# A change to a kernel

A Trainium2 kernel in Tile for eight cores. Each change is traced through the code before it is run; then its result is given, and at the end why.

## The inputs

From the reference program:

~~~python
kernel_name = 'mk_decoder_postln_d1_seqx_r8_79df36'
~~~

The reference program's inputs, by name, type and shape, before any split over the cores:

~~~text
x: bfloat16 [1, 1024, 128]
ctx_1024: bfloat16 [1, 6404, 128]
L0_attn_Wu: bfloat16 [128, 128]
L0_attn_bu: bfloat16 [128]
L0_attn_Wv: bfloat16 [128, 128]
L0_attn_bv: bfloat16 [128]
L0_attn_W1: bfloat16 [64, 64]
L0_attn_b1: bfloat16 [64]
L0_attn_W2: bfloat16 [64, 64]
L0_attn_b2: bfloat16 [64]
L0_attn_W3: bfloat16 [64, 128]
L0_attn_b3: bfloat16 [128]
L0_attn_Wo: bfloat16 [128, 128]
L0_attn_bo: bfloat16 [128]
L0_xattn_ln_l_w: bfloat16 [128]
L0_xattn_ln_l_b: bfloat16 [128]
L0_xattn_ln_c_w: bfloat16 [128]
L0_xattn_ln_c_b: bfloat16 [128]
L0_xattn_Wq: bfloat16 [128, 1024]
L0_xattn_Wkv: bfloat16 [128, 2048]
L0_xattn_Wo: bfloat16 [1024, 128]
L0_xattn_bo: bfloat16 [128]
L0_ffn_Wr: bfloat16 [8, 128]
L0_ffn_We: bfloat16 [8, 128, 128]
~~~

## The kernel

This version passes the check below. Parts that the changes do not touch are left out, as marked.

~~~python
import math
import ml_dtypes
import numpy as np
import concourse.bass as bass
import concourse.tile as tile
from concourse import mybir
from concourse.kernels.custom_comms.mesh import tile_mesh_einops_device
BF = mybir.dt.bfloat16
F32 = mybir.dt.float32
ACT = mybir.ActivationFunctionType
ALU = mybir.AluOpType
AX = mybir.AxisListType
ENG = mybir.EngineType
C8 = ("core_a", "core_b", "hbm")
GROUPS = [list(range(8))]
EPS = 1e-5
CAP = 385
E11 = float(np.exp(11.0))
EM11 = float(np.exp(-11.0))
RA, RB = 104, 96
def input_shard_spec():
    return {
        "L0_attn_Wu": (None, C8),
        "L0_attn_bu": (C8,),
        "L0_attn_Wv": (None, C8),
        "L0_attn_bv": (C8,),
        "L0_attn_W3": (None, C8),
        "L0_attn_b3": (C8,),
# ... lines 29 to 31 left out
def _tables():
    bf = ml_dtypes.bfloat16
    L, E = 1024, 64
    pos = np.arange(L, dtype=np.float64)[:, None]
    div = np.exp(np.arange(0, E, 2, dtype=np.float64) * -(math.log(10000.0) / E))
    pe = np.zeros((L, E))
    pe[:, 0::2] = np.sin(pos * div)
    pe[:, 1::2] = np.cos(pos * div)
    peT = pe.T.astype(np.float32)
    hi = peT.astype(bf)
    lo = (peT - hi.astype(np.float32)).astype(bf)
    pe_hl = np.concatenate([hi, lo], 0)
    th = np.pi * (2 * np.arange(128) + 1) / 256.0
    r = np.arange(128)
    t = np.arange(256)
    fwd = np.concatenate([np.cos(np.outer(r, th)), -np.sin(np.outer(r, th))], 1)
    inv = np.concatenate([np.cos(np.outer(th, t)), -np.sin(np.outer(th, t))], 1) / 128.0
    eye = np.eye(128)
    cen = eye - 1.0 / 128
    up = np.triu(np.ones((128, 128)), 1)
    sel = np.tile(np.eye(16), (8, 1))
    sel2 = np.zeros((128, 12))
    sel2[:24] = np.tile(np.eye(12), (2, 1))
    dec = np.exp(-0.01 * (np.arange(8)[None, :] * 128 + np.arange(128)[:, None])).astype(np.float32)
    ca = np.concatenate([eye, fwd], 1).astype(np.float32).astype(bf)
    cb = np.concatenate([inv, cen, up, sel, sel2], 1).astype(np.float32).astype(bf)
    return pe_hl, ca, cb, dec
def kernel(tc, ins, outs):
    nc = tc.nc
    out = outs[0]
    pe_np, ca_np, cb_np, dec_np = _tables()
    pe_d = nc.inline_tensor(pe_np, name="tab_pe")
    ca_d = nc.inline_tensor(ca_np, name="tab_ca")
    cb_d = nc.inline_tensor(cb_np, name="tab_cb")
    dec_d = nc.inline_tensor(dec_np, name="tab_dec")
    pid = nc.partition_id()
# ... lines 68 to 74 stand in the diff
        tc.psum_pool(name="psM", bufs=2) as psM,
        tc.manual_schedule(engines={ENG.PE, ENG.Activation, ENG.DVE}),
    ):
        def bank():
            return psM.tile([128, 512], F32, name="m", tag="m")
        def bankb():
            return psM.tile([128, 1024], BF, name="mb", tag="m")
        def sbank():
            return psS.tile([128, 2, 512], F32, name="S", tag="S")
        mm = nc.tensor.matmul
        V, A = nc.vector, nc.scalar
        pe = cp.tile([128, 1024], BF, name="pe")
        ca = cp.tile([128, 384], BF, name="ca")
        cb = cp.tile([128, 796], BF, name="cb")
        x_nat = cp.tile([128, 8, 128], BF, name="x_nat")
        cxa = cp.tile([RA, 4, 128], BF, name="cxa")
        cxb = cp.tile([RB, 4, 128], BF, name="cxb")
        cxt = cp.tile([4, 128], BF, name="cxt")
# ... lines 93 to 100 stand in the diff
        wkv = cp.tile([128, 2, 128], BF, name="wkv")
        wo2 = cp.tile([128, 128], BF, name="wo2")
        wr_n = cp.tile([8, 128], BF, name="wr_n")
        we = cp.tile([128, 8, 128], BF, name="we")
# ... lines 105 to 129 stand in the diff
        nc.sync.dma_start(wq[:], ins["L0_xattn_Wq"][:, :])
        nc.sync.dma_start(cxt[:], ctx[6400:6404, :])
        nc.sync.dma_start(wo2[:], ins["L0_xattn_Wo"][:, :])
        nc.gpsimd.dma_start(wr_n[:], ins["L0_ffn_Wr"][:, :])
        nc.gpsimd.dma_start(we[:], ins["L0_ffn_We"][:, :, :].rearrange("e d f -> d e f"))
        ident = ca[:, 0:128]
        fwd = ca[:, 128:384]
        inv = cb[:, 0:512]
        cen = cb[:, 512:640]
# ... lines 139 to 145 stand in the diff
        avg = cp.tile([128, 128], BF, name="avg")
        V.memset(avg[:], 1.0 / 128)
# ... lines 148 to 243 stand in the diff
            for w, src in ((0, vri), (1, vsw)):
                n = 8 - k
                t = wp.tile([128, 2, 8, 16], BF, name=f"t{w}{k}")
# ... lines 247 to 254 stand in the diff
            mm(pc, inv[:, ri * 256 : ri * 256 + 128], ys[:, ri], start=(ri == 0), stop=False, skip_group_check=True)
        for ri in range(2):
# ... lines 257 to 262 stand in the diff
            nc.tensor.transpose(pt[0:16, tb * 128 : tb * 128 + 128], yb[:, tb, :], ident)
        V.tensor_copy(ysend[:, 0:512], pt[0:16, 0:512])
        A.copy(ysend[:, 512:1024], pt[0:16, 512:1024])
        yT = cp.tile([128, 1024], BF, name="yT")
        tile_mesh_einops_device(tc, yT[:], ysend[:], repeat="R c n -> S (R c) n", replica_groups=GROUPS, stream="y")
# ... lines 268 to 274 stand in the diff
        colsb = cp.tile([128, 6], BF, name="colsb")
# ... lines 276 to 287 stand in the diff
        mm(pcol[:, 9:10], cen, colsb[:, 0:1], start=True, stop=True, skip_group_check=True)
        mm(pcol[:, 10:11], cen, colsb[:, 5:6], start=True, stop=True, skip_group_check=True)
        bcol = cp.tile([128, 8], F32, name="bcol")
# ... lines 291 to 300 stand in the diff
        def kv_mm(ci, pk, pvv):
            src, c, base = chunks[ci]
            flat = src[:].rearrange("p r s -> p (r s)")
            n = min(512, flat.shape[1] - c)
            mm(pk[:, 0:n], wkvf[:, 0, :], flat[:, c : c + n], start=True, stop=True)
            for i in range(n // 128):
                mm(pvv[:, i * 128 : i * 128 + 128], flat[:, c + i * 128 : c + i * 128 + 128], wkvf[:, 1, :], start=True, stop=True, skip_group_check=True)
            return base + c, n
        def kev(eng, o, n, pk):
            if eng is A:
                A.activation(kT[:, o : o + n], pk[:, 0:n], ACT.Identity, bias=b_k)
            else:
# ... lines 313 to 324 stand in the diff
            mm(dst, cen, xT[:, sl], start=True, stop=False)
            mm(dst, wo1[:], yT[:, sl], start=False, stop=False)
# ... lines 327 to 333 stand in the diff
        mm(pvar, avg[:], sq[:], start=True, stop=True)
        l2 = ep.tile([128, 256], F32, name="l2")
        A.activation(l2[:], pvar, ACT.Ln, bias=epsb[:, 1:2], scale=1.0 + EPS)
# ... lines 337 to 423 stand in the diff
                ps = bank()
                for w in range(2):
# ... lines 426 to 494 stand in the diff
                ts = slice(i * 128, i * 128 + 128)
                mm(lgp[:, 8 * i : 8 * i + 8], zh[:, ts], wrT[:], start=(i == 0), stop=False, skip_group_check=True)
                mm(lgp[:, 8 * i : 8 * i + 8], zl[:, ts], wrT[:], start=False, stop=True, skip_group_check=True)
# ... lines 498 to 557 stand in the diff
            nc.sync.dma_start(out[0, qs, :].rearrange("(a p) f -> p a f", p=128), ob[:])
        def qk(i):
            p, b = divmod(i, 25)
            S = psS.tile([128, 2, 2, NQ], F32, name="S", tag="S")
            for j in range(2):
                s0 = (b * 2 + j) * 128
                for c in range(2):
                    for h in range(2):
                        hs = slice(64 * h, 64 * h + 64)
                        mm(S[64 * c : 64 * c + 64, h, j, :], kT[hs, s0 + 64 * c : s0 + 64 * c + 64], qT[hs, p * NQ : p * NQ + NQ], start=True, stop=True, skip_group_check=True)
            return S
        ods = {0: None}
        def av(i):
            p, b = divmod(i, 25)
            if b == 0:
                ods[p] = psO.tile([128, 2, 2, NQ], F32, name="od")
            od, P = ods[p], Ps.pop(i)
            for j in range(2):
                s = b * 2 + j
                for oi in range(2):
                    for rh in range(2):
                        rs_ = slice(64 * rh, 64 * rh + 64)
                        for h in range(2):
                            w = vS[rs_, s, 64 * h : 64 * h + 64] if oi == 0 else ones[rs_, 0:64]
                            mm(od[64 * h : 64 * h + 64, rh, oi, :], w, P[rs_, h, j, :], start=(s == 0 and oi == 0), stop=(s == 49 and rh == 1), skip_group_check=True)
            if b == 24:
                ts = slice(32 * p, 32 * p + 4)
                for oi in range(2):
                    for h in range(2):
                        w = vT[ts, 64 * h : 64 * h + 64] if oi == 0 else ones[ts, 0:64]
                        mm(od[64 * h : 64 * h + 64, 0, oi, :], w, Pt[ts, h, :], start=False, stop=True, skip_group_check=True)
        def evac(p):
            od = ods[p]
            o1 = ep.tile([128, 2, NQ], F32, name="o1")
            V.tensor_copy(o1[:], od[:, 1])
# ... lines 593 to 604 stand in the diff
            V.tensor_scalar(P[:], P[:], E11, EM11, op0=ALU.min, op1=ALU.max)
# ... lines 606 to 636 stand in the diff
~~~

## The check

Each version is built for the chip and then run in the instruction-level simulator with its race detector on. The run must end, and the outputs must be finite and agree with the reference within bounds. A version can fail by a data race, a semaphore race, a deadlock, NaN or inf, wrong values, a read of memory that it has not written, or a refusal by the build. The simulator fills memory that was never written with NaN and refuses most reads of bytes that still belong to an earlier tile. Tile gives a tile its slot at its first write; tiles of one tag take their slots in the order in which the code first writes them, while other ready work may be reordered; a deadlock over slots is found when the kernel is built.

## Change 1, to the kernel above

~~~diff
--- before.py
+++ after.py
@@ -68,7 +68,7 @@
     with (
         tc.sbuf_pool(name="const", bufs=1) as cp,
         tc.sbuf_pool(name="work", bufs=1) as wp,
-        tc.sbuf_pool(name="ptile", bufs=5) as pp,
+        tc.sbuf_pool(name="ptile", bufs=7) as pp,
         tc.sbuf_pool(name="ep", bufs=2) as ep,
         tc.psum_pool(name="psS", bufs=2) as psS,
         tc.psum_pool(name="psO", bufs=1) as psO,
@@ -93,8 +93,9 @@
         w1 = cp.tile([128, 64], BF, name="w1")
         w2 = cp.tile([128, 64], BF, name="w2")
         w3 = cp.tile([128, 16], BF, name="w3")
+        b12 = cp.tile([128, 2], BF, name="b12")
         wuv = cp.tile([128, 32], BF, name="wuv")
-        row = cp.tile([1, 176 + 768], BF, name="row")
+        row = cp.tile([1, 48 + 768], BF, name="row")
         dec = cp.tile([128, 8], F32, name="dec")
         wo1 = cp.tile([128, 128], BF, name="wo1")
         wq = cp.tile([128, 128], BF, name="wq")
@@ -105,25 +106,27 @@
         ctx = ins["ctx_1024"][0]
         def rowload(eng, a, n, name):
             eng.dma_start(row[0:1, a : a + n], ins[name][:].unsqueeze(0))
-        nc.scalar.dma_start(pe[:], pe_d[:, :])
-        nc.sync.dma_start(ca[:], ca_d[:, :])
+        def dup(eng, dst, name, n):
+            eng.dma_start(dst, ins[name][:, :].unsqueeze(0).to_broadcast([2, 64, n]))
+        nc.sync.dma_start(cxa[:], ctx[bass.ds(pid * 800, 4 * RA), :].rearrange("(p j) d -> p j d", j=4))
+        dup(nc.scalar, w1[:], "L0_attn_W1", 64)
+        nc.sync.dma_start(pe[:], pe_d[:, :])
+        nc.scalar.dma_start(ca[:], ca_d[:, :])
         nc.sync.dma_start(x_nat[:], ins["x"][0].rearrange("(p a) d -> p a d", a=8))
-        nc.scalar.dma_start(w1[:], ins["L0_attn_W1"][:, :].unsqueeze(0).to_broadcast([2, 64, 64]))
-        rowload(nc.scalar, 0, 64, "L0_attn_b1")
-        nc.sync.dma_start(cxa[:], ctx[bass.ds(pid * 800, 4 * RA), :].rearrange("(p j) d -> p j d", j=4))
-        nc.scalar.dma_start(w2[:], ins["L0_attn_W2"][:, :].unsqueeze(0).to_broadcast([2, 64, 64]))
-        rowload(nc.gpsimd, 64, 64, "L0_attn_b2")
-        nc.scalar.dma_start(w3[:], ins["L0_attn_W3"][:, :].unsqueeze(0).to_broadcast([2, 64, 16]))
-        rowload(nc.gpsimd, 128, 16, "L0_attn_bu")
-        rowload(nc.gpsimd, 144, 16, "L0_attn_bv")
-        rowload(nc.gpsimd, 160, 16, "L0_attn_b3")
+        nc.scalar.dma_start(b12[:, 0:1], ins["L0_attn_b1"][:].unsqueeze(1).unsqueeze(0).to_broadcast([2, 64, 1]))
+        dup(nc.scalar, w2[:], "L0_attn_W2", 64)
+        nc.gpsimd.dma_start(b12[:, 1:2], ins["L0_attn_b2"][:].unsqueeze(1).unsqueeze(0).to_broadcast([2, 64, 1]))
+        rowload(nc.gpsimd, 0, 16, "L0_attn_bu")
+        rowload(nc.gpsimd, 16, 16, "L0_attn_bv")
+        rowload(nc.gpsimd, 32, 16, "L0_attn_b3")
         nc.sync.dma_start(wuv[:, 0:16], ins["L0_attn_Wu"][:, :])
         nc.sync.dma_start(wuv[:, 16:32], ins["L0_attn_Wv"][:, :])
+        dup(nc.sync, w3[:], "L0_attn_W3", 16)
         nc.gpsimd.dma_start(dec[:], dec_d[:, :])
+        nc.sync.dma_start(cxb[:], ctx[bass.ds(pid * 800 + 4 * RA, 4 * RB), :].rearrange("(p j) d -> p j d", j=4))
         nc.sync.dma_start(cb[:], cb_d[:, :])
-        nc.sync.dma_start(cxb[:], ctx[bass.ds(pid * 800 + 4 * RA, 4 * RB), :].rearrange("(p j) d -> p j d", j=4))
         for i, n in enumerate(["L0_attn_bo", "L0_xattn_ln_l_w", "L0_xattn_ln_l_b", "L0_xattn_ln_c_w", "L0_xattn_ln_c_b", "L0_xattn_bo"]):
-            rowload(nc.gpsimd, 176 + 128 * i, 128, n)
+            rowload(nc.gpsimd, 48 + 128 * i, 128, n)
         wkv_v = ins["L0_xattn_Wkv"][:, :].rearrange("d (g n) -> d g n", g=2)
         nc.sync.dma_start(wkv[:], wkv_v[:, :, bass.ds(pid * 128, 128)])
         nc.sync.dma_start(wo1[:], ins["L0_attn_Wo"][:, :])
@@ -139,7 +142,8 @@
         upm = cb[:, 640:768]
         sel = cb[:, 768:784]
         sel2 = cb[0:24, 784:796]
-        ones = cp.tile([128, 512], BF, name="ones")
+        A.preload_act_table_set("gelu_apprx_tanh_and_others")
+        ones = cp.tile([128, 128], BF, name="ones")
         V.memset(ones[:], 1.0)
         w3z = cp.tile([128, 2, 16], BF, name="w3z")
         V.memset(w3z[:], 0.0)
@@ -148,96 +152,101 @@
         epsb = cp.tile([128, 2], F32, name="epsb")
         V.memset(epsb[:, 0:1], EPS)
         V.memset(epsb[:, 1:2], EPS * EPS)
-        mhalf = cp.tile([128, 4], F32, name="mhalf")
+        mhalf = cp.tile([128, 16], F32, name="mhalf")
         V.memset(mhalf[:], -0.5)
+        econ = cp.tile([128, 2], F32, name="econ")
+        V.memset(econ[:], float(np.e))
         kTz = cp.tile([128, 4, 2, 128], BF, name="kTz")
-        V.memset(kTz[:], 0.0)
-        A.preload_act_table_set("gelu_apprx_tanh_and_others")
+        nc.gpsimd.memset(kTz[:], 0.0)
+        def cstat1(cx, mv, j, R):
+            st = ep.tile([R, 6], F32, name="bst")
+            V.bn_stats(st[:], cx[:, j, :])
+            V.bn_aggr(mv[:, j, :], st[:])
+        def prsqrt(o, i, R, n):
+            nc.gpsimd.tensor_scalar(o, i, EPS, None, op0=ALU.add)
+            nc.gpsimd.tensor_tensor(o, o, mhalf[0:R, 0:n], op=ALU.pow)
+        def crstd(mv, R, nm):
+            rs = wp.tile([R, 4], F32, name=f"crs{nm}")
+            prsqrt(rs[:], mv[:, :, 1], R, 4)
+            nm_ = wp.tile([R, 4], F32, name=f"cnm{nm}")
+            nc.gpsimd.tensor_tensor(nm_[:], mv[:, :, 0], rs[:], op=ALU.mult)
+            nc.gpsimd.tensor_scalar(nm_[:], nm_[:], -1.0, None, op0=ALU.mult)
+            return rs, nm_
+        def cnorm(cx, R, st, nm):
+            rs, nm_ = st
+            cn = wp.tile([R, 4, 128], BF, name=f"cn{nm}")
+            for j in range(4):
+                A.activation(cn[:, j, :], cx[:, j, :], ACT.Identity, bias=nm_[:, j : j + 1], scale=rs[:, j : j + 1])
+            return cn
+        cAa = cp.tile([128, 8, 4 * RA], BF, name="cAa")
+        cAb = cp.tile([128, 8, 4 * RB], BF, name="cAb")
+        cTa = cp.tile([128, 4 * RA], BF, name="cTa")
+        cTb = cp.tile([128, 4 * RB], BF, name="cTb")
+        def ctransp(cn, R, cT):
+            ps = bankb()
+            for j in range(4):
+                nc.tensor.transpose(ps[:, j * R : j * R + R], cn[:, j, :], ca[0:R, 0:R])
+            A.copy(cT[:], ps[:, 0 : 4 * R])
+        mva = wp.tile([RA, 4, 2], F32, name="mva")
+        mvb = wp.tile([RB, 4, 2], F32, name="mvb")
+        for j in range(4):
+            cstat1(cxa, mva, j, RA)
+        sta = crstd(mva, RA, "a")
+        b12f = cp.tile([128, 2], F32, name="b12f")
+        V.tensor_copy(b12f[:, 0:1], b12[:, 0:1])
         sc1 = sbank()
         for hf in range(2):
             hs = slice(64 * hf, 64 * hf + 64)
-            mm(sc1[hs, 0, :], w1[:], pe[:, hf * 512 : hf * 512 + 512], start=True, stop=False, skip_group_check=True)
+            mm(sc1[hs, 0, :], w1[:], pe[:, hf * 512 : hf * 512 + 512], start=True, stop=True, skip_group_check=True)
+        h1 = wp.tile([128, 512], BF, name="h1")
+        A.activation(h1[:], sc1[:, 0, :], ACT.Gelu_apprx_tanh, bias=b12f[:, 0:1])
+        xT = cp.tile([128, 1024], BF, name="xT")
+        xTv = xT[:].rearrange("d (p a) -> d a p", a=8)
+        px = [bankb(), bankb()]
+        pxv = [t[:, 0:512].rearrange("d (a p) -> d a p", a=4) for t in px]
+        for i in range(4):
+            nc.tensor.transpose(pxv[0][:, i, :], x_nat[:, i, :], ident)
+        V.tensor_copy(xTv[:, 0:4, :], pxv[0])
+        V.tensor_copy(b12f[:, 1:2], b12[:, 1:2])
         for hf in range(2):
             hs = slice(64 * hf, 64 * hf + 64)
-            mm(sc1[hs, 0, :], row[0:1, 0:64], ones[0:1, :], start=False, stop=True, skip_group_check=True)
-        h1 = wp.tile([128, 512], BF, name="h1")
-        A.activation(h1[:], sc1[:, 0, :], ACT.Gelu_apprx_tanh)
-        xT = cp.tile([128, 1024], BF, name="xT")
-        xTv = xT[:].rearrange("d (p a) -> d a p", a=8)
-        px = bankb()
-        for i in range(8):
-            nc.tensor.transpose(px[:, i * 128 : i * 128 + 128], x_nat[:, i, :], ident)
-        pxv = px[:].rearrange("d (a p) -> d a p", a=8)
-        V.tensor_copy(xTv[:, 0:4, :], pxv[:, 0:4, :])
-        A.copy(xTv[:, 4:8, :], pxv[:, 4:8, :])
-        def cstats(cx, R, nm):
-            mv = wp.tile([R, 4, 2], F32, name=f"mv{nm}")
-            for j in range(4):
-                st = ep.tile([R, 6], F32, name="bst")
-                V.bn_stats(st[:], cx[:, j, :])
-                V.bn_aggr(mv[:, j, :], st[:])
-            rs = wp.tile([R, 4], F32, name=f"crs{nm}")
-            nc.gpsimd.tensor_scalar(rs[:], mv[:, :, 1], EPS, None, op0=ALU.add)
-            nc.gpsimd.tensor_tensor(rs[:], rs[:], mhalf[0:R, :], op=ALU.pow)
-            return mv, rs
-        def cnorm(cx, R, mv, rs, nm):
-            cn = wp.tile([R, 4, 128], BF, name=f"cn{nm}")
-            for j in range(4):
-                V.tensor_scalar(cn[:, j, :], cx[:, j, :], mv[:, j, 0:1], rs[:, j : j + 1], op0=ALU.subtract, op1=ALU.mult)
-            return cn
-        mva, rsa = cstats(cxa, RA, "a")
-        for hf in range(2):
-            hs = slice(64 * hf, 64 * hf + 64)
-            mm(sc1[hs, 1, :], w2[hs, :], h1[hs, :], start=True, stop=False, skip_group_check=True)
-        for hf in range(2):
-            hs = slice(64 * hf, 64 * hf + 64)
-            mm(sc1[hs, 1, :], row[0:1, 64:128], ones[0:1, :], start=False, stop=True, skip_group_check=True)
+            mm(sc1[hs, 1, :], w2[hs, :], h1[hs, :], start=True, stop=True, skip_group_check=True)
         h2 = wp.tile([128, 512], BF, name="h2")
-        A.activation(h2[:], sc1[:, 1, :], ACT.Gelu_apprx_tanh)
-        A.preload_act_table_set("natural_log_exp_and_others")
+        for i in range(4, 8):
+            nc.tensor.transpose(pxv[1][:, i - 4, :], x_nat[:, i, :], ident)
+        V.tensor_copy(xTv[:, 4:8, :], pxv[1])
+        A.activation(h2[:], sc1[:, 1, :], ACT.Gelu_apprx_tanh, bias=b12f[:, 1:2])
         for hf in range(2):
             V.tensor_copy(w3z[64 * hf : 64 * hf + 64, hf, :], w3[64 * hf : 64 * hf + 64, :])
         sc2 = sbank()
         pu = sc2[:, 0, 0:256].rearrange("p (a c) -> p a c", a=8)
-        mm(pu, ones[0:1, 0:128], row[0:1, 128:160].unsqueeze(1).to_broadcast([1, 8, 32]), start=True, stop=False, skip_group_check=True)
+        ph = sc2[:, 0, 256:384].rearrange("p (a c) -> p a c", a=8)
+        mm(pu, ones[0:1, :], row[0:1, 0:32].unsqueeze(1).to_broadcast([1, 8, 32]), start=True, stop=False, skip_group_check=True)
+        mm(ph, ones[0:1, :], row[0:1, 32:48].unsqueeze(1).to_broadcast([1, 8, 16]), start=False, stop=False, skip_group_check=True)
         for tb in range(8):
             mm(pu[:, tb, :], xT[:, tb * 128 : tb * 128 + 128], wuv[:], start=False, stop=True, skip_group_check=True)
+        for tb in range(8):
+            mm(ph[:, tb, :], h2[:, (tb % 4) * 128 : (tb % 4) * 128 + 128], w3z[:, tb // 4, :], start=False, stop=True, skip_group_check=True)
         vb = wp.tile([128, 8, 16], BF, name="vb")
         V.tensor_copy(vb[:], pu[:, :, 16:32])
+        hd = wp.tile([128, 8, 16], BF, name="hd")
+        V.tensor_tensor(hd[:], ph, dec[:].unsqueeze(2).to_broadcast([128, 8, 16]), op=ALU.mult)
         ub = wp.tile([128, 8, 16], F32, name="ub")
+        A.copy(ub[:], pu[:, :, 0:16])
         def spectrum(bk, src):
             pv = bk.rearrange("p (b a c) -> p b a c", b=2, a=8)
             for ri in range(2):
                 mm(pv[:, ri], fwd[:, ri * 128 : ri * 128 + 128], src, start=True, stop=True, skip_group_check=True)
             return pv
         pv = spectrum(sc2[:, 1, 0:256], vb[:])
-        ph = sc2[:, 0, 256:384].rearrange("p (a c) -> p a c", a=8)
-        mm(ph, ones[0:1, 0:128], row[0:1, 160:176].unsqueeze(1).to_broadcast([1, 8, 16]), start=False, stop=False, skip_group_check=True)
-        for tb in range(8):
-            mm(ph[:, tb, :], h2[:, (tb % 4) * 128 : (tb % 4) * 128 + 128], w3z[:, tb // 4, :], start=False, stop=True, skip_group_check=True)
         vri = wp.tile([128, 2, 8, 16], BF, name="vri")
         vsw = wp.tile([128, 2, 8, 16], BF, name="vsw")
         V.tensor_copy(vri[:], pv)
+        pv = spectrum(sc2[:, 1, 256:512], hd[:])
+        hri = wp.tile([128, 2, 8, 16], BF, name="hri")
+        A.copy(hri[:], pv)
         V.tensor_scalar(vsw[:, 0], vri[:, 1], -1.0, None, op0=ALU.mult)
         V.tensor_copy(vsw[:, 1], vri[:, 0])
-        cna = cnorm(cxa, RA, mva, rsa, "a")
-        hd = wp.tile([128, 8, 16], BF, name="hd")
-        V.tensor_tensor(hd[:], ph, dec[:].unsqueeze(2).to_broadcast([128, 8, 16]), op=ALU.mult)
-        cAa = cp.tile([128, 8, 4 * RA], BF, name="cAa")
-        cAb = cp.tile([128, 8, 4 * RB], BF, name="cAb")
-        cTa = cp.tile([128, 4 * RA], BF, name="cTa")
-        cTb = cp.tile([128, 4 * RB], BF, name="cTb")
-        def ctransp(cn, R, cT, eng):
-            ps = bankb()
-            for j in range(4):
-                nc.tensor.transpose(ps[:, j * R : j * R + R], cn[:, j, :], ca[0:R, 0:R])
-            eng(cT[:], ps[:, 0 : 4 * R])
-        ctransp(cna, RA, cTa, A.copy)
-        tile_mesh_einops_device(tc, cAa[:], cTa[:], repeat="R p s -> S p R s", replica_groups=GROUPS, stream="c")
-        pv = spectrum(sc2[:, 1, 256:512], hd[:])
-        hri = wp.tile([128, 2, 8, 16], BF, name="hri")
-        V.tensor_copy(hri[:], pv)
-        A.copy(ub[:], pu[:, :, 0:16])
         py = bank()
         pyv = py[:, 0:256].rearrange("p (b a c) -> p b a c", b=2, a=8)
         for k in range(8):
@@ -247,8 +256,14 @@
                 hb = hri[:, w, k, :].unsqueeze(1).unsqueeze(1).to_broadcast([128, 2, n, 16])
                 V.tensor_tensor(t[:, :, 0:n, :], src[:, :, 0:n, :], hb, op=ALU.mult)
                 mm(pyv[:, :, k:8, :], ident, t[:, :, 0:n, :], start=(k == 0 and w == 0), stop=(k == 7 and w == 1), skip_group_check=True)
+        cna = cnorm(cxa, RA, sta, "a")
+        ctransp(cna, RA, cTa)
+        tile_mesh_einops_device(tc, cAa[:], cTa[:], repeat="R p s -> S p R s", replica_groups=GROUPS, stream="c")
+        A.preload_act_table_set("natural_log_exp_and_others")
         ys = wp.tile([128, 2, 8, 16], BF, name="ys")
         V.tensor_copy(ys[:], pyv)
+        cstat1(cxb, mvb, 0, RB)
+        cstat1(cxb, mvb, 1, RB)
         ps = bank()
         pc = ps[:, 0:128].rearrange("p (a c) -> p a c", a=8)
         for ri in range(2):
@@ -257,6 +272,9 @@
             mm(pc[:, 1:8, :], inv[:, ri * 256 + 128 : ri * 256 + 256], ys[:, ri, 0:7, :], start=False, stop=(ri == 1), skip_group_check=True)
         yb = wp.tile([128, 8, 16], BF, name="yb")
         V.tensor_tensor(yb[:], pc, ub[:], op=ALU.mult)
+        cstat1(cxb, mvb, 2, RB)
+        cstat1(cxb, mvb, 3, RB)
+        stb = crstd(mvb, RB, "b")
         ysend = wp.tile([16, 1024], BF, name="ysend")
         pt = bankb()
         for tb in range(8):
@@ -268,7 +286,7 @@
         sc3 = sbank()
         pcol = sc3[:, 0, 0:16]
         for i in range(6):
-            mm(pcol[:, i : i + 1], row[0:1, 176 + 128 * i : 304 + 128 * i], ones[0:1, 0:1], start=True, stop=True, skip_group_check=True)
+            mm(pcol[:, i : i + 1], row[0:1, 48 + 128 * i : 176 + 128 * i], ones[0:1, 0:1], start=True, stop=True, skip_group_check=True)
         cols = cp.tile([128, 6], F32, name="cols")
         V.tensor_copy(cols[:], pcol[:, 0:6])
         c_lw, c_cw = cols[:, 1:2], cols[:, 3:4]
@@ -276,12 +294,6 @@
         V.tensor_copy(colsb[:], pcol[:, 0:6])
         wkvf = cp.tile([128, 2, 128], BF, name="wkvf")
         V.tensor_scalar(wkvf[:], wkv[:], c_cw, None, op0=ALU.mult)
-        wqf = cp.tile([128, 128], BF, name="wqf")
-        V.tensor_scalar(wqf[:], wq[:], c_lw, 0.125, op0=ALU.mult, op1=ALU.mult)
-        wm = wp.tile([128, 1], F32, name="wm")
-        V.tensor_reduce(wm[:], wo1[:], axis=AX.X, op=ALU.add)
-        wmn = wp.tile([128, 128], BF, name="wmn")
-        V.tensor_scalar(wmn[:], avg[:], wm[:], -1.0, op0=ALU.mult, op1=ALU.mult)
         mm(pcol[:, 6:7], wq[:], colsb[:, 2:3], start=True, stop=True, skip_group_check=True)
         mm(pcol[:, 7:8], wkv[:, 0, :], colsb[:, 4:5], start=True, stop=True, skip_group_check=True)
         mm(pcol[:, 8:9], wkv[:, 1, :], colsb[:, 4:5], start=True, stop=True, skip_group_check=True)
@@ -291,10 +303,12 @@
         V.tensor_copy(bcol[:, 0:5], pcol[:, 6:11])
         V.tensor_scalar(bcol[:, 0:1], bcol[:, 0:1], 0.125, None, op0=ALU.mult)
         b_q, b_k, b_v, b_o1, b_o2, b_po = [bcol[:, i : i + 1] for i in range(6)]
-        mvb, rsb = cstats(cxb, RB, "b")
-        cnb = cnorm(cxb, RB, mvb, rsb, "b")
-        ctransp(cnb, RB, cTb, V.tensor_copy)
-        tile_mesh_einops_device(tc, cAb[:], cTb[:], repeat="R p s -> S p R s", replica_groups=GROUPS, stream="c")
+        wqf = cp.tile([128, 128], BF, name="wqf")
+        V.tensor_scalar(wqf[:], wq[:], c_lw, 0.125, op0=ALU.mult, op1=ALU.mult)
+        wm = wp.tile([128, 1], F32, name="wm")
+        V.tensor_reduce(wm[:], wo1[:], axis=AX.X, op=ALU.add)
+        wmn = wp.tile([128, 128], BF, name="wmn")
+        V.tensor_scalar(wmn[:], avg[:], wm[:], -1.0, op0=ALU.mult, op1=ALU.mult)
         kT = cp.tile([128, 6400], BF, name="kT")
         vS = cp.tile([128, 50, 128], BF, name="vS")
         chunks = [(cAa, c, 0) for c in range(0, 3328, 512)] + [(cAb, c, 3328) for c in range(0, 3072, 512)]
@@ -313,12 +327,22 @@
                 V.tensor_scalar(kT[:, o : o + n], pk[:, 0:n], b_k, None, op0=ALU.add)
         def vev(eng, o, n, pvv):
             (A.copy if eng is A else V.tensor_copy)(vS[:, o // 128 : (o + n) // 128, :], pvv[:, 0:n].rearrange("p (a c) -> p a c", c=128))
-        NPRE = 5
         od0 = psO.tile([128, 2, 512], F32, name="od")
-        for ci in range(NPRE):
-            o, n = kv_mm(ci, od0[:, 0, :], od0[:, 1, :])
-            kev(A, o, n, od0[:, 0, :])
-            vev(A, o, n, od0[:, 1, :])
+        kvb = [(od0[:, 0, :], od0[:, 1, :])]
+        kvn = [0]
+        def kv_pre(banks):
+            ci = kvn[0]
+            kvn[0] += 1
+            pk, pvv = banks if banks else (bank(), bank())
+            o, n = kv_mm(ci, pk, pvv)
+            kev(A, o, n, pk)
+            vev(V, o, n, pvv)
+        cnb = cnorm(cxb, RB, stb, "b")
+        kv_pre(kvb[0])
+        ctransp(cnb, RB, cTb)
+        tile_mesh_einops_device(tc, cAb[:], cTb[:], repeat="R p s -> S p R s", replica_groups=GROUPS, stream="c")
+        kv_pre(None)
+        kv_pre(kvb[0])
         x1 = cp.tile([128, 1024], F32, name="x1")
         qT = cp.tile([128, 1024], BF, name="qT")
         def zmm(dst, sl):
@@ -327,7 +351,7 @@
             mm(dst, wmn[:], yT[:, sl], start=False, stop=True)
         s0 = slice(0, 256)
         zt = sbank()
-        pz, pvar, pq = zt[:, 0, 0:256], zt[:, 1, 0:256], zt[:, 0, 256:512]
+        pz, pvar = zt[:, 0, 0:256], zt[:, 1, 0:256]
         zmm(pz, s0)
         sq = ep.tile([128, 256], BF, name="sq1")
         A.activation(sq[:], pz, ACT.Square, bias=b_o1)
@@ -337,87 +361,84 @@
         A.activation(l2[:], l2[:], ACT.Exp, scale=-0.5)
         lat = ep.tile([128, 256], BF, name="lat")
         V.scalar_tensor_tensor(lat[:], pz, b_o1, l2[:], op0=ALU.add, op1=ALU.mult)
+        pq0 = bank()
+        mm(pq0[:, 0:256], wqf[:], lat[:], start=True, stop=True)
         l1 = ep.tile([128, 256], F32, name="l1")
         A.activation(l1[:], pvar, ACT.Ln, bias=epsb[:, 0:1])
         A.activation(l1[:], l1[:], ACT.Exp, scale=-0.5)
-        pq0 = bank()
-        mm(pq0[:, 0:256], wqf[:], lat[:], start=True, stop=True)
         V.tensor_scalar(qT[:, s0], pq0[:, 0:256], b_q, None, op0=ALU.add)
         V.scalar_tensor_tensor(x1[:, s0], pz, b_o1, l1[:], op0=ALU.add, op1=ALU.mult)
+        kv_pre(kvb[0])
         wrT = cp.tile([128, 8], BF, name="wrT")
         vT = cp.tile([128, 128], BF, name="vT")
         Pt = cp.tile([128, 2, 256], BF, name="Pt")
-        ident32 = cp.tile([128, 128], F32, name="ident32")
         def bg_first():
-            for ci in range(NPRE, len(chunks)):
+            for ci in range(kvn[0], len(chunks)):
                 pk, pvv = bank(), bank()
                 o, n = kv_mm(ci, pk, pvv)
                 kev(V, o, n, pk)
-                yield
+                yield 1
                 vev(V, o, n, pvv)
-                yield
-            ps = bankb()
-            nc.tensor.transpose(ps[:, 0:8], wr_n[:], ca[0:8, 0:8])
-            V.tensor_copy(wrT[:], ps[:, 0:8])
+                yield 1
             st = ep.tile([4, 6], F32, name="bstt")
             mvt = wp.tile([4, 2], F32, name="mvt")
             V.bn_stats(st[:], cxt[:])
             V.bn_aggr(mvt[:], st[:])
             lt = wp.tile([4, 1], F32, name="lt")
-            A.activation(lt[:], mvt[:, 1:2], ACT.Ln, bias=epsb[0:4, 0:1])
-            A.activation(lt[:], lt[:], ACT.Exp, scale=-0.5)
+            prsqrt(lt[:], mvt[:, 1:2], 4, 1)
+            zs = wp.tile([128, 768], F32, name="zs")
+            sqr = wp.tile([128, 768], BF, name="sqr")
+            for c in range(3):
+                cs = slice(256 * c, 256 * c + 256)
+                ps = bank()
+                zmm(ps[:, 0:256], slice(256 + 256 * c, 512 + 256 * c))
+                yield 1
+                V.tensor_scalar(zs[:, cs], ps[:, 0:256], b_o1, None, op0=ALU.add)
+                V.tensor_tensor(sqr[:, cs], zs[:, cs], zs[:, cs], op=ALU.mult)
             cnt = wp.tile([4, 128], BF, name="cnt")
             V.tensor_scalar(cnt[:], cxt[:], mvt[:, 0:1], lt[:], op0=ALU.subtract, op1=ALU.mult)
-            yield
-            ps = bankb()
-            nc.tensor.transpose(ps[:, 0:4], cnt[:], ca[0:4, 0:4])
+            yield 1
+            ps = bank()
+            for b in range(6):
+                mm(ps[:, b : b + 1], sqr[:, 128 * b : 128 * b + 128], avg[:, 0:1], start=True, stop=True, skip_group_check=True)
+            psb = bankb()
+            nc.tensor.transpose(psb[:, 0:4], cnt[:], ca[0:4, 0:4])
+            nc.tensor.transpose(psb[:, 8:16], wr_n[:], ca[0:8, 0:8])
+            yield 1
+            rr = wp.tile([128, 12], F32, name="rr")
+            V.tensor_scalar(rr[:, 0:6], ps[:, 0:6], 1.0 + EPS, EPS * EPS, op0=ALU.mult, op1=ALU.add)
+            V.tensor_scalar(rr[:, 6:12], ps[:, 0:6], EPS, None, op0=ALU.add)
+            nc.gpsimd.tensor_tensor(rr[:], rr[:], mhalf[:, 0:12], op=ALU.pow)
             cTt = wp.tile([128, 4], BF, name="cTt")
-            V.tensor_copy(cTt[:], ps[:, 0:4])
-            yield
+            V.tensor_copy(cTt[:], psb[:, 0:4])
+            V.tensor_copy(wrT[:], psb[:, 8:16])
+            bvb = wp.tile([128, 1], BF, name="bvb")
+            V.tensor_copy(bvb[:], b_v)
+            yield 1
             ps = bank()
             mm(ps[:, 0:4], wkvf[:, 0, :], cTt[:], start=True, stop=True, skip_group_check=True)
+            mm(ps[:, 8:9], wo2[:], bvb[:], start=True, stop=True, skip_group_check=True)
             for p in range(4):
                 mm(ps[32 * p : 32 * p + 4, 128:256], cTt[:], wkvf[:, 1, :], start=True, stop=True, skip_group_check=True)
+            yield 1
             for p in range(4):
                 for h in range(2):
                     hs = slice(64 * h, 64 * h + 64)
                     V.tensor_scalar(kTz[hs, p, h, 32 * p : 32 * p + 4], ps[hs, 0:4], b_k[hs, :], None, op0=ALU.add)
+            V.tensor_copy(bcol[:, 5:6], ps[:, 8:9])
             for p in range(4):
                 V.tensor_copy(vT[32 * p : 32 * p + 4, :], ps[32 * p : 32 * p + 4, 128:256])
-            bvb = wp.tile([128, 1], BF, name="bvb")
-            V.tensor_copy(bvb[:], b_v)
-            yield
-            ps = bank()
-            mm(ps[:, 0:1], wo2[:], bvb[:], start=True, stop=True)
-            V.tensor_copy(bcol[:, 5:6], ps[:, 0:1])
-            zs = wp.tile([128, 768], F32, name="zs")
-            sqr = wp.tile([128, 768], BF, name="sqr")
-            for c in range(3):
-                ps = bank()
-                zmm(ps[:, 0:256], slice(256 + 256 * c, 512 + 256 * c))
-                yield
-                V.tensor_scalar(zs[:, 256 * c : 256 * c + 256], ps[:, 0:256], b_o1, None, op0=ALU.add)
-                V.tensor_tensor(sqr[:, 256 * c : 256 * c + 256], zs[:, 256 * c : 256 * c + 256], zs[:, 256 * c : 256 * c + 256], op=ALU.mult)
-            yield
-            ps = bank()
-            for b in range(6):
-                mm(ps[:, b : b + 1], sqr[:, 128 * b : 128 * b + 128], avg[:, 0:1], start=True, stop=True, skip_group_check=True)
-            yield
-            rr = wp.tile([128, 12], F32, name="rr")
-            V.tensor_scalar(rr[:, 0:6], ps[:, 0:6], 1.0 + EPS, EPS * EPS, op0=ALU.mult, op1=ALU.add)
-            V.tensor_scalar(rr[:, 6:12], ps[:, 0:6], EPS, None, op0=ALU.add)
-            A.activation(rr[:], rr[:], ACT.Ln)
-            A.activation(rr[:], rr[:], ACT.Exp, scale=-0.5)
-            yield
+            yield 2
             rhl = wp.tile([128, 24], BF, name="rhl")
             V.tensor_copy(rhl[:, 0:12], rr[:])
             V.tensor_tensor(rhl[:, 12:24], rr[:], rhl[:, 0:12], op=ALU.subtract)
-            yield
+            yield 1
             ps = bankb()
             nc.tensor.transpose(ps[0:24, 0:128], rhl[:], ident)
+            yield 1
             rT = wp.tile([24, 128], BF, name="rT")
             V.tensor_copy(rT[:], ps[0:24, 0:128])
-            yield
+            yield 1
             latr = wp.tile([128, 768], BF, name="latr")
             for c in range(3):
                 cs = slice(256 * c, 256 * c + 256)
@@ -426,69 +447,77 @@
                     for b in range(2):
                         k = 6 * w + 2 * c + b
                         mm(ps[:, w * 256 + b * 128 : w * 256 + b * 128 + 128], sel2[:, k : k + 1].to_broadcast([24, 128]), rT[:], start=True, stop=True, skip_group_check=True)
-                yield
+                yield 1
                 V.tensor_tensor(latr[:, cs], zs[:, cs], ps[:, 0:256], op=ALU.mult)
                 V.tensor_tensor(x1[:, 256 + 256 * c : 512 + 256 * c], zs[:, cs], ps[:, 256:512], op=ALU.mult)
-                yield
+                yield 1
                 ps = bank()
                 mm(ps[:, 0:256], wqf[:], latr[:, cs], start=True, stop=True)
-                yield
+                yield 1
                 V.tensor_scalar(qT[:, 256 + 256 * c : 512 + 256 * c], ps[:, 0:256], b_q, None, op0=ALU.add)
+                if c == 0:
+                    yield 1
+            yield 1
             ps = bank()
             pst = ps[:].rearrange("k (h q) -> k h q", h=2)
             for h in range(2):
                 for p in range(4):
                     mm(pst[:, h, :], kTz[:, p, h, :], qT[:, 256 * p : 256 * p + 256], start=(p == 0), stop=(p == 3), skip_group_check=True)
-            yield
+            yield 2
             A.activation(Pt[:], pst, ACT.Exp)
-            yield
+            yield 2
             V.tensor_scalar(Pt[:], Pt[:], E11, EM11, op0=ALU.min, op1=ALU.max)
         masks = cp.tile([128, 8, 8], BF, name="masks")
         NQ = 256
         def epilogue(p, os, last):
+            G = V if last else nc.gpsimd
             qs = slice(p * NQ, p * NQ + NQ)
             ld = ep.tile([128, NQ], F32, name="ld")
+            on = ep.tile([128, NQ], BF, name="on")
             if last:
                 A.activation(ld[:], os[:, 1, :], ACT.Ln)
                 A.activation(ld[:], ld[:], ACT.Exp, scale=-1.0)
+                V.tensor_tensor(on[:], os[:, 0, :], ld[:], op=ALU.mult)
             else:
-                for g in range(2):
-                    V.reciprocal(ld[:, g * 128 : g * 128 + 128], os[:, 1, g * 128 : g * 128 + 128])
-                    yield
-            on = ep.tile([128, NQ], BF, name="on")
-            V.tensor_tensor(on[:], os[:, 0, :], ld[:], op=ALU.mult)
-            yield
+                for g in range(4):
+                    gs = slice(g * 64, g * 64 + 64)
+                    V.reciprocal(ld[:, gs], os[:, 1, gs])
+                    yield 1
+                V.tensor_tensor(on[:], os[:, 0, :], ld[:], op=ALU.mult)
+                yield 1
             ps = bank()
             mm(ps[:, 0:NQ], wo2[:], on[:], start=True, stop=True)
-            yield
+            yield 1
             pout = ep.tile([128, NQ], BF, name="pout")
             V.tensor_scalar(pout[:], ps[:, 0:NQ], b_po, None, op0=ALU.add)
             rs = ep.tile([128, NQ], BF, name="rs")
             tile_mesh_einops_device(tc, rs[:], pout[:], rearrange="R (S a) n -> S (R a) n", replica_groups=GROUPS, stream="y")
-            for _ in range(4):
-                yield
+            yield 4
             ps = bank()
             mm(ps[0:16, 0:NQ], sel, rs[:], start=True, stop=True)
-            yield
+            yield 1
             a16 = ep.tile([16, NQ], BF, name="a16")
             V.tensor_copy(a16[:], ps[0:16, 0:NQ])
             at = ep.tile([128, NQ], BF, name="at")
             tile_mesh_einops_device(tc, at[:], a16[:], repeat="R c n -> S (R c) n", replica_groups=GROUPS, stream="y")
-            for _ in range(3):
-                yield
+            yield 4
             ps = bank()
             mm(ps[:, 0:NQ], cen, at[:], start=True, stop=True)
-            yield
+            yield 1
             zc = ep.tile([128, NQ], F32, name="zc")
             V.scalar_tensor_tensor(zc[:], ps[:, 0:NQ], b_o2, x1[:, qs], op0=ALU.add, op1=ALU.add)
+            yield 1
             zh = ep.tile([128, NQ], BF, name="zh")
             V.tensor_copy(zh[:], zc[:])
-            yield
             zl = ep.tile([128, NQ], BF, name="zl")
             V.tensor_tensor(zl[:], zc[:], zh[:], op=ALU.subtract)
             sq = ep.tile([128, NQ], BF, name="sq2")
-            V.tensor_tensor(sq[:], zh[:], zh[:], op=ALU.mult)
-            yield
+            if last:
+                A.activation(sq[:], zc[:], ACT.Square)
+            else:
+                yield 1
+                V.tensor_tensor(sq[:], zh[:], zh[:], op=ALU.mult)
+            yield 1
             ps = bank()
             lgp = ps[:, 256:274]
             for i in range(2):
@@ -498,60 +527,81 @@
                 mm(lgp[:, 16 + i : 17 + i], sq[:, ts], avg[:, 0:1], start=False, stop=True, skip_group_check=True)
                 mm(ps[:, ts], zh[:, ts], ident, start=False, stop=False, skip_group_check=True)
                 mm(ps[:, ts], zl[:, ts], ident, start=False, stop=True, skip_group_check=True)
-            yield
+            yield 1
             lg = ep.tile([128, 18], F32, name="lg")
             V.tensor_copy(lg[:], lgp)
             rsd = ep.tile([128, 2], F32, name="rsd")
-            A.activation(rsd[:], lg[:, 16:18], ACT.Ln, bias=epsb[:, 0:1])
-            A.activation(rsd[:], rsd[:], ACT.Exp, scale=-0.5)
+            if last:
+                A.activation(rsd[:], lg[:, 16:18], ACT.Ln, bias=epsb[:, 0:1])
+                A.activation(rsd[:], rsd[:], ACT.Exp, scale=-0.5)
+            else:
+                prsqrt(rsd[:], lg[:, 16:18], 128, 2)
             lgv = lg[:, 0:16].rearrange("p (a e) -> p a e", a=2)
             m8 = ep.tile([128, 2, 8], F32, name="m8")
             for i in range(2):
                 V.max(m8[:, i, :], lgv[:, i, :])
             mk = masks[:, 2 * p : 2 * p + 2, :]
             V.tensor_tensor(mk, lgv, m8[:, :, 1:2].to_broadcast([128, 2, 8]), op=ALU.is_ge)
-            wt = ep.tile([128, 2, 8], F32, name="wt")
-            V.tensor_tensor(wt[:], lgv, m8[:, :, 0:1].to_broadcast([128, 2, 8]), op=ALU.subtract)
-            yield
-            V.tensor_tensor(wt[:], wt[:], rsd[:].unsqueeze(2).to_broadcast([128, 2, 8]), op=ALU.mult)
-            A.activation(wt[:], wt[:], ACT.Exp)
-            acc = ep.tile([128, 2, 128], F32, name="acc")
-            for i in range(2):
-                V.tensor_scalar(acc[:, i, :], ps[:, 128 * i : 128 * i + 128], rsd[:, i : i + 1], None, op0=ALU.mult)
+            yield 1
+            mk1 = ep.tile([128, 2, 8], F32, name="mk1")
+            V.tensor_tensor(mk1[:], lgv, m8[:, :, 0:1].to_broadcast([128, 2, 8]), op=ALU.is_ge)
+            dm = ep.tile([128, 2], F32, name="dm")
+            G.tensor_tensor(dm[:], m8[:, :, 1], m8[:, :, 0], op=ALU.subtract)
+            G.tensor_tensor(dm[:], dm[:], rsd[:], op=ALU.mult)
+            if last:
+                A.activation(dm[:], dm[:], ACT.Exp)
+            else:
+                G.tensor_tensor(dm[:], econ[:], dm[:], op=ALU.pow)
             pp_ = ps[:, 288:304].rearrange("p (a e) -> p a e", a=2)
             mm(pp_, upm, mk, start=False, stop=False, skip_group_check=True)
             for j in range(2 * p):
-                mm(pp_, ones[:, 0:128], masks[:, j : j + 1, :].to_broadcast([128, 2, 8]), start=False, stop=False, skip_group_check=True)
-            mm(pp_[:, 1, :], ones[:, 0:128], masks[:, 2 * p, :], start=False, stop=True, skip_group_check=True)
-            yield
-            V.tensor_tensor(wt[:], wt[:], mk, op=ALU.mult)
+                mm(pp_, ones[:], masks[:, j : j + 1, :].to_broadcast([128, 2, 8]), start=False, stop=False, skip_group_check=True)
+            mm(pp_[:, 1, :], ones[:], masks[:, 2 * p, :], start=False, stop=True, skip_group_check=True)
+            yield 1
+            kp = ep.tile([128, 2, 8], F32, name="kp")
+            V.scalar_tensor_tensor(kp[:], pp_, float(CAP) - 0.5, mk, op0=ALU.is_lt, op1=ALU.mult)
+            acc = ep.tile([128, 2, 128], F32, name="acc")
+            V.tensor_copy(acc[:], ps[:, 0:256].rearrange("p (a f) -> p a f", a=2))
+            yield 3
             dn = ep.tile([128, 2], F32, name="dn")
-            V.tensor_reduce(dn[:], wt[:], axis=AX.X, op=ALU.add)
+            V.tensor_scalar(dn[:], dm[:], 1.0, None, op0=ALU.add)
             V.reciprocal(dn[:], dn[:])
-            V.tensor_tensor(dn[:], dn[:], rsd[:], op=ALU.mult)
-            V.tensor_tensor(wt[:], wt[:], dn[:].unsqueeze(2).to_broadcast([128, 2, 8]), op=ALU.mult)
-            V.scalar_tensor_tensor(wt[:], pp_, float(CAP) - 0.5, wt[:], op0=ALU.is_lt, op1=ALU.mult)
+            V.tensor_scalar(dm[:], dn[:], -1.0, 1.0, op0=ALU.mult, op1=ALU.add)
+            V.tensor_tensor(dn[:], dn[:], dm[:], op=ALU.subtract)
+            wt = ep.tile([128, 2, 8], F32, name="wt")
+            V.tensor_tensor(wt[:], mk1[:], dn[:].unsqueeze(2).to_broadcast([128, 2, 8]), op=ALU.mult)
+            V.tensor_tensor(wt[:], wt[:], dm[:].unsqueeze(2).to_broadcast([128, 2, 8]), op=ALU.add)
+            V.tensor_tensor(wt[:], wt[:], kp[:], op=ALU.mult)
+            for g in range(2):
+                pxs = [bank(), bank()]
+                for i in range(2):
+                    mm(pxs[i][:], zh[:, i * 128 : i * 128 + 128], we[:, g * 4 : g * 4 + 4, :].rearrange("d e f -> d (e f)"), start=True, stop=True)
+                yield 1
+                for e in range(4):
+                    for i in range(2):
+                        V.scalar_tensor_tensor(
+                            acc[:, i, :], pxs[i][:, e * 128 : e * 128 + 128], wt[:, i, g * 4 + e : g * 4 + e + 1], acc[:, i, :], op0=ALU.mult, op1=ALU.add
+                        )
+                    if e < 3:
+                        yield 1
+            yield 1
+            mv2 = ep.tile([128, 2, 2], F32, name="mv2")
+            sts = [ep.tile([128, 6], F32, name=f"bst2{i}") for i in range(2)]
             for i in range(2):
-                for g in range(2):
-                    px_ = bank()
-                    mm(px_[:], zh[:, i * 128 : i * 128 + 128], we[:, g * 4 : g * 4 + 4, :].rearrange("d e f -> d (e f)"), start=True, stop=True)
-                    yield
-                    for e in range(4):
-                        V.scalar_tensor_tensor(
-                            acc[:, i, :], px_[:, e * 128 : e * 128 + 128], wt[:, i, g * 4 + e : g * 4 + e + 1], acc[:, i, :], op0=ALU.mult, op1=ALU.add
-                        )
-                        if e == 1:
-                            yield
-            yield
-            mv2 = ep.tile([128, 2, 2], F32, name="mv2")
+                V.bn_stats(sts[i][:], acc[:, i, :])
             for i in range(2):
-                st = ep.tile([128, 6], F32, name="bst2")
-                V.bn_stats(st[:], acc[:, i, :])
-                V.bn_aggr(mv2[:, i, :], st[:])
+                V.bn_aggr(mv2[:, i, :], sts[i][:])
+            yield 1
             rs3 = ep.tile([128, 2], F32, name="rs3")
-            A.activation(rs3[:], mv2[:, :, 1], ACT.Ln, bias=epsb[:, 0:1])
-            A.activation(rs3[:], rs3[:], ACT.Exp, scale=-0.5)
-            yield
+            G.tensor_tensor(rs3[:], mv2[:, :, 1], rsd[:], op=ALU.mult)
+            G.tensor_tensor(rs3[:], rs3[:], rsd[:], op=ALU.mult)
+            if last:
+                A.activation(rs3[:], rs3[:], ACT.Ln, bias=epsb[:, 0:1])
+                A.activation(rs3[:], rs3[:], ACT.Exp, scale=-0.5)
+            else:
+                prsqrt(rs3[:], rs3[:], 128, 2)
+            G.tensor_tensor(rs3[:], rs3[:], rsd[:], op=ALU.mult)
+            yield 3
             ob = ep.tile([128, 2, 128], BF, name="ob")
             for i in range(2):
                 V.tensor_scalar(ob[:, i, :], acc[:, i, :], mv2[:, i, 0:1], rs3[:, i : i + 1], op0=ALU.subtract, op1=ALU.mult)
@@ -593,12 +643,19 @@
             os = ep.tile([128, 2, NQ], F32, name="os")
             V.tensor_tensor(os[:], od[:, 0], o1[:], op=ALU.add)
             return os
-        N = 100
+        N, LAG = 100, 3
         Ss = {0: qk(0), 1: qk(1)}
         Ps = {}
-        bgs = [bg_first()]
+        bgs = [[bg_first(), 0]]
         pending = []
         hold = False
+        def av_next():
+            k = pending.pop(0)
+            av(k)
+            if k % 25 == 24:
+                p = k // 25
+                return p, evac(p)
+            return None
         for i in range(N):
             P = pp.tile([128, 2, 2, NQ], BF, name="P")
             A.activation(P[:], Ss.pop(i)[:], ACT.Exp)
@@ -606,31 +663,33 @@
             Ps[i] = P
             if i + 2 < N:
                 Ss[i + 2] = qk(i + 2)
-            if i >= 1:
-                pending.append(i - 1)
+            if i >= LAG:
+                pending.append(i - LAG)
             if hold:
                 hold = False
             else:
-                while pending:
-                    k = pending.pop(0)
-                    av(k)
-                    if k % 25 == 24:
-                        p = k // 25
-                        bgs.append(epilogue(p, evac(p), False))
-                        hold = True
+                for _ in range(2):
+                    if pending:
+                        done = av_next()
+                        if done:
+                            bgs.append([epilogue(*done, False), i + 2])
+                            hold = True
+                            break
+            n = 0
+            for b in list(bgs):
+                while n < (2 if i < 25 else 1) and b[1] <= i:
+                    try:
+                        w = next(b[0])
+                        b[1] = i + w if w > 1 else i
+                        n += 1
+                    except StopIteration:
+                        bgs.remove(b)
                         break
-            for _ in range(2 if i < 25 or i % 25 >= 18 else 1):
-                while bgs:
-                    try:
-                        next(bgs[0])
-                        break
-                    except StopIteration:
-                        bgs.pop(0)
+        pending += range(N - LAG, N)
+        while bgs:
+            for _ in bgs.pop(0)[0]:
+                pass
         while pending:
-            av(pending.pop(0))
-        av(N - 1)
-        while bgs:
-            for _ in bgs.pop(0):
-                pass
-        for _ in epilogue(3, evac(3), True):
+            done = av_next()
+        for _ in epilogue(*done, True):
             pass
~~~

### Trace

**Step 1: the hunks in order.**
- Pools: `ptile` goes from 5 to 7 slots.
- Constants: new `b12` [128,2]; `row` shrinks to 816 columns.
- Loads: reordered; `dup` helper; b1 and b2 go to `b12`; row offsets become 0, 16, 32 and 48+128i.
- Setup: gelu preload moves earlier; `ones` becomes 128 wide, `mhalf` 16; new `econ`; `kTz` cleared on GpSimd.
- Front: `cstat1`, `prsqrt`, `crstd`; `cnorm` on ScalarE; gelu biases become operands; `px` becomes two `m` tiles; `ph` is accumulated beside `pu`.
- Convolution: context transpose, mesh and statistics are moved around it.
- Columns: the `row` slices change; `wqf`, `wm`, `wmn` move later.
- KV: four `kv_pre` calls, three in `od0` and one in `m` banks.
- `bg_first`: reordered, with yields that carry waits.
- Epilogue: GpSimd `pow`, unscaled `acc`, two-bank `pxs`, new top-2 formula.
- Loop: lag 3, several generators interleaved, new drain.

**Step 2: loads and columns.** The `row` readers are `row[0:1, 0:32]` (bu, bv), `row[0:1, 32:48]` (b3) and `48 + 128 * i : 176 + 128 * i`, ending at 816 for i=5. Each range has a `rowload` at the same offset. `b12` column 0 goes to `b12f[:, 0:1]` before the first gelu, and column 1 before the second. The broadcast [2,64,1] names 128 elements for a [128,1] destination. Its runs are 2 bytes, which is slow only. The printed `ones` readers need at most 128 columns. `ident32` has no printed reader left.

**Step 3: PSUM totals.** `psS` holds 2 × 2 banks, `psO` 2 and `psM` 2, which makes 8, unchanged.

**Step 4: front-end slots.** The order in tag `m` is px[0], px[1], py, ctransp a, pc, pt, ctransp b, then the two `kv_pre(None)` banks and `pq0`. With two slots, py can take px[0]'s, read by `V.tensor_copy(xTv[:, 0:4, :], pxv[0])` earlier. ctransp a can take px[1]'s, also copied earlier. pc can take py's, read by the `ys` copy written before pc. pt can take the one freed by `A.copy(cT[:], ...)`, which precedes it. Later tiles follow the same pattern. In tag `S`, sc3 follows sc1's last gelu read, and zt follows the sc2 reads by `hri`, `hd` and `ub`. No writer waits on a reader behind it.

**Step 5: written bits in sc2.** Does `ph` with `start=False` pick up stale data? The Trainium skill's PSUM page says a first matmul with its flag clears the whole 2 KiB bank over the quadrants written, and that a later flagless one overwrites where the bit is clear. `mm(pu, ..., start=True` clears bank 0 on all 128 partitions. `ph` at columns 256:384 then overwrites with the bias, and both groups add. No further `start=True` hits that bank. Bank 1 holds only single-shot spectra, so clearing its bits loses no sum.

**Step 6: new engine operands.** GpSimd may not touch PSUM. `prsqrt` reads `mv`, `mvt`, `lg` and `rs3`; `G.tensor_tensor` reads `m8`, `rsd`, `dm`, `mv2` and `econ`; `rr` is written by VectorE from PSUM first. All of these are SBUF. The widest `mhalf` slice is `mhalf[:, 0:12]` of 16. `cnorm` passes [R,1] fp32 scale and bias, giving (x − mean)·rstd since `nm_` = −mean·rstd. The activation tables: both gelus precede `preload_act_table_set("natural_log_exp_and_others")`, and only copies and Identity stand between.

**Step 7: bg_first by hand.** There are 7+6 = 13 chunks; `kvn` is 4 when the generator starts, so 9 remain at two steps each. Two steps a trip put chunk 4 in i=0 and chunk 12 in i=8. qk(8), the first to need column 2048, is written at i=6; qk(24) is at i=22. Steps 25 and 26 fall in i=12, and the wait skips i=13. `qT` for p=1 is written at i=17, while qk(25) is written at i=23. `qT` is complete at i=20, `pst` is at i=21, its Exp at i=23, the clamp at i=25. The tail matmul on `Pt` comes in av(24) at i=27, after the clamp. The `pst` bank stays held over a wait of 2, but no other generator exists before i=27.

**Step 8: interleaved epilogues.** The question is whether one epilogue holds an `m` bank while another asks for two in `pxs`, with the freeing read behind it on VectorE. Epilogue 0 enters at i=27, eligible at 29. Step 7 at 35 waits to 39, step 9 at 40 to 44, step 17 at 51 to 54, step 28 at 64 to 67, where it ends. Epilogue 1 is eligible at 54, but epilogue 0 takes the single step until 64. Epilogue 1 thus gets i=65, 66 and 67: only its first reciprocals, no bank. It waits 71→75, 76→80 and 87→90. Epilogue 2, eligible at 79, runs at 79, 88 and 89: reciprocals again. So no two epilogues hold banks together. Within one, `ps` is last read by `kp` and `acc` before `yield 3`, and both slots are free for `pxs`. For g=1 the g=0 reads precede the matmuls.

**Step 9: `ep` slots.** Each epilogue first-writes a tag once and at most two are open; every tag has two slots. Epilogue 2's `ld` reuses epilogue 0's, dead since `on`.

**Step 10: P slots and the drain.** av(i−3) follows P(i). At i=27 av(24) sets `hold`, i=28 skips, i=29 runs av(25) and av(26). When P(29) is written, 25 to 29 are live: 5 of 7. The new od tile's first write, av(25), follows `evac(0)`'s reads. At the end `pending` is 97, 98, 99; the old epilogues drain first, and av(99) returns `done` for p=3. All tiles were written earlier in order.

**Step 11: the arithmetic.** Formerly `acc` was rsd·(z + Σ w·px). Now `acc` omits rsd, and rs3 = rsd·(var·rsd² + eps)^−½, which restores it exactly. Top-2 weights: dn = 1/(1+e^dm), dm = 1−dn, and wt = mk1·(dn−dm)+dm, masked by `kp`, giving p1 and p2 with the capacity test kept. The stacked `rr` repeats the earlier Ln/Exp formulas as powers of −0.5.

**Step 12: meshes and space.** Stream `c` carries cAa then cAb; stream `y` carries yT and then each epilogue's pair in order on every core. The first kv read of cAa waits only on sends already issued. The mesh internals are not printed. Growth is small: two P slots add 4 KiB.

**Step 13: weighing.** No fault was found. The riskiest new access is `pxs` taking both `m` banks while generators interleave; it closes on `b[1] = i + w if w > 1 else i` with the one-step budget, which lets the younger epilogue reach only reciprocals. The version is expected to pass, with remaining doubt in the unprinted mesh code and the tiny bias DMA.

Verdict before the run: it passes the check (chance of passing: 85 in 100).

### Result

The version passed the check.

## Why change 1 passed

A near version read memory that it had not written, or went out of bounds:

~~~text
concourse.bass_interp.WorkerFailure: Worker process crashed during simulation: 1 (exit code 1), 2 (exit code 1), 3 (exit code 1), 4 (exit code 1), 5 (exit code 1), 6 (exit code 1), 7 (exit code 1), 8 (exit code 1)
Worker 1 raised RuntimeError: Attempt to read data for sbuf tensor Pt_492 (id: 100) accessed memory that's uninitialized
(The other workers' errors are in this exception's `raised`, and on stderr.)
~~~

From that version to this one:

~~~diff
--- before.py
+++ after.py
@@ -678,5 +678,5 @@
             n = 0
             for b in list(bgs):
-                while n < (2 if i < 14 else 1) and b[1] <= i:
+                while n < (2 if i < 25 else 1) and b[1] <= i:
                     try:
                         w = next(b[0])
~~~

One place that can break is `Pt`, the 4-row tail term. It is written by `A.activation(Pt[:], pst, ACT.Exp)` and clamped in `bg_first`, and read as `Pt[ts, h, :]` in `av(24)`. The code orders the two only by how fast the loop advances the generator, so the write must be traced before the read.

`bg_first` yields 42 times, 18 of them for the nine remaining chunks. Under `while n < (2 if i < 25 else 1) and b[1] <= i`, steps 25 and 26 run at i=12 and `yield 2` skips i=13. Two steps a trip then put step 41 (`pst`) at i=21. Its `yield 2` puts the Exp at i=23, and the next one the clamp at i=25. With `LAG` 3, `av(24)` is written at i=27, so both precede it.

The near version has `2 if i < 14`. It takes one step a trip from i=14: step 27 at i=14, step 41 at i=28, the Exp at i=30 and the clamp at i=32. `av(24)` at i=27 reads first, and the message names it: `Attempt to read data for sbuf tensor Pt_492` "accessed memory that's uninitialized".

The deciding rule, that a matmul's read of a never-written SBUF tile stops the run, comes from the message; the trip numbers come from the code.

The trace in hindsight. The forecast was right. Step 7 decided it: it put `pst` at i=21, "its Exp at i=23, the clamp at i=25" and the `Pt` matmul at i=27, and all four recount correctly. 

Step 13 named `pxs` as the riskiest access; the near run shows that the two-step budget guarding `Pt` was also a thin place, with the read only two trips after the clamp.

Step 12 rested on mesh code that is not printed, and step 13 left the tiny bias DMA in doubt, though step 2 had called it slow only. The pass settles the correctness of both in the simulator, not their speed; a chip was not run.

To carry over. When work in a generator is interleaved with a main loop by a step budget and yield waits, count its yields to the trip where each tile is first written and compare that with the trip where the loop first reads it.
